# A change to a kernel

A Trainium2 kernel in raw Bass. Each change is traced through the code before it is run; then its result is given, and at the end why.

## The inputs

From the reference program:

~~~python
kernel_name = 'mk_recurrent_d1_jaxref_r8_870a1b'
~~~

The reference program's inputs, by name, type and shape:

~~~text
L0_attn_x: float32 [16, 256, 128]
L0_attn_w_q: float32 [128, 128]
L0_attn_w_k: float32 [8, 128]
L0_attn_w_v: float32 [8, 128]
L0_attn_w_out: float32 [128, 128]
L0_attn_softmax_scale: float32 [1]
L0_ffn_norm_scale: float32 [128]
L0_ffn_gate_w: float32 [128, 8]
L0_ffn_gate_b: float32 [8]
L0_ffn_mlp1_w: float32 [8, 128, 512]
L0_ffn_mlp1_b: float32 [8, 512]
L0_ffn_mlp2_w: float32 [8, 256, 128]
L0_ffn_mlp2_b: float32 [8, 128]
~~~

## The kernel

This version passes the check below. Parts that the changes do not touch are left out, as marked.

~~~python
from contextlib import ExitStack
import math
import numpy as np
import concourse.bass as bass
from concourse import mybir
from concourse.alu_op_type import AluOpType as ALU
ACT = mybir.ActivationFunctionType
F32 = mybir.dt.float32
BF16 = mybir.dt.bfloat16
I32 = mybir.dt.int32
AX = mybir.AxisListType.X
P = 128
B, S, D = 16, 256, 128
HEADS = 16
DK = D // HEADS
TOKENS = B * S
TILES = TOKENS // P
E, INNER, TOPK = 8, 256, 2
LIMIT, ALPHA, EPS = 7.0, 1.702, 1e-5
# ... lines 20 to 22 left out
HU = HEADS // 2
# ... lines 24 to 26 left out
KALL, KTOP = 96, 93
QS = 8
ROWS = 2 * P
# ... lines 30 to 38 left out
PADS = EB // PAD_TILES
CHUNKS = ((0, 2), (2, 2), (4, 4), (8, 4), (12, 4), (16, 4), (20, 4), (24, 4), (28, 4))
KEYS = ((0, 4), (4, 12), (16, 16))
# ... lines 42 to 55 stand in the diff
    return w + 4 if w + 4 < len(CHUNKS) else 0
def ring_items(w):
# ... lines 58 to 61 left out
    items = exps[0] + exps[1]
# ... lines 63 to 65 left out
    if c:
        items += [("xT", c)]
    items += exps[3]
    if c:
        items += [("q", c)]
    if w == RANK_AT:
# ... lines 72 to 77 stand in the diff
    items += exps[6]
    if c:
        items += [("kv", c)]
    if w == KEYS_AT:
        items += [("keys", 1), ("keys", 2)]
    if w in LATE_KEYS_AT:
# ... lines 84 to 91 left out
BEFORE_EXPERTS = len(FIRST_ITEMS) + sum(len(ring_items(w)) for w in range(EXPERTS_W))
RING = FIRST_ITEMS + [item for w in range(LAST_W + 1) for item in ring_items(w)]
RING_NO = {item: i for i, item in enumerate(RING)}
X_BANK = BEFORE_EXPERTS % 3
WIDE_FROM = len(FIRST_ITEMS) + sum(len(ring_items(w)) for w in range(UNITS))
WIDE_BANKS = (3, 4, 5, 6, WIDE_FROM % 3, (WIDE_FROM + 1) % 3, (WIDE_FROM + 2) % 3)
def ring_bank(item):
    i = RING_NO[item]
    return i % 3 if i < WIDE_FROM else WIDE_BANKS[(i - WIDE_FROM) % 7]
# ... lines 101 to 104 left out
def y_bank(v):
    return (X_BANK + 1 + (v + BLOCKS) % 2) % 3
def build(nc, x, wq, w24, wout, nscale, gate_b, w1, b1, w2, b2, scale, out):
    ctx = ExitStack()
    with ctx:
        def sb(name, shape, dt=F32):
            return ctx.enter_context(nc.sbuf_tensor(name, shape, dt))
# ... lines 112 to 118 stand in the diff
        rows = sb("rows", [P, TILES, TOPK, ROW])
        x_all = rows[:, :, :, :].rearrange("p t k c -> p (t k c)")[:, 0:TILES * D].rearrange("p (t d) -> p t d", d=D)
        s_b = sb("s_b", [P, 9, 2 * D])
# ... lines 122 to 131 stand in the diff
        ns_col = sb("ns_col", [P, 1])
        gb_row = sb("gb_row", [P, E])
        sc_col = sb("sc_col", [P, 1])
        ident = sb("ident", [P, P])
        ident_b = sb("ident_b", [P, P], BF16)
        before = sb("before", [P, P], BF16)
        ones_b = sb("ones_b", [P, P], BF16)
# ... lines 139 to 144 left out
        mv = sb("mv", [P, TILES, 2])
        lnb = sb("lnb", [P, 9, TILES])
        rstd, rms = lnb[:, 0, :], lnb[:, 1, :]
        kvg = sb("kvg", [P, TILES, 24])
        k_rows = key_mem[:, :].bitcast(BF16)[:, 0:TILES * KALL].rearrange("p (t c) -> p t c", c=KALL)
# ... lines 150 to 155 stand in the diff
        xnT = early[:, 0:1024].rearrange("p (a c) -> p a c", a=2)
        q_all = early[:, 1024:5120]
# ... lines 158 to 180 left out
        rs = sb("rs", [P, 10, TILES])
        rt = [w2_sb[:, i * TILES * E:(i + 1) * TILES * E] for i in range(8)]
# ... lines 183 to 199 left out
        st6 = scratch[:, 1640:1640 + TILES * 6].rearrange("p (t c) -> p t c", c=6)
        k_rest = scratch[:, 1840:1840 + 16 * DK].rearrange("p (t d) -> p t d", d=DK)
        ps = ctx.enter_context(nc.psum_tensor("ps", [P, 8, 512], F32))
# ... lines 203 to 209 stand in the diff
            xs_in0 xs_in1 xs_in2 xs_in3 xs_in4 xs_in5 xs_in6 xs_in7 xs_in8 xs_in9 xs_in10 xs_in11 w_st0 w_st1 w_st2 w_st3 w_st4 w_st5 w_st6 w_st7 xsT_ps xsT_sb h_ps glu_ok lin_ok top_ok hid_ok y_ps y_ok
            y_out0 y_out1 y_out2 y_out3 y_out4 y_out5 yb_in0 yb_in1 yb_in2 xr_in f1_ok f_ok th_ok gm_ok g_ok so_ok o_ok sd_ok od_ok out_done""".split()
        m = {n: sem(n) for n in names}
        x_in = [m[f"x_in{i}"] for i in range(6)]
        q_w = [m["q_w0"], m["q_w1"]]
# ... lines 215 to 220 left out
        N_WP, N_W = 4, 3
# ... lines 222 to 232 left out
        def keys_for(tile):
            return 1 + max(i for i, (a, n) in enumerate(KEY_BANKS) if a <= tile)
# ... lines 235 to 241 stand in the diff
                if w == EXPERTS_W:
                    for q in range(-1, BLOCKS + 2):
# ... lines 244 to 251 left out
        def _(sp):
            xv = x.rearrange("(t p) d -> p t d", p=P)
            for i, (a, n) in enumerate(((0, 2), (2, 2), (4, 4), (8, 8), (16, 8), (24, 8))):
                if i == 3:
# ... lines 256 to 262 stand in the diff
                sp.dma_start(dst, src).then_inc(m["w_in"], 16)
            def write_q(i):
                if i < 1:
                    sp.wait_ge(m["qd_ok"], 1)
                else:
                    sp.wait_ge(m["qp_ok"], 4 * i)
# ... lines 269 to 308 left out
            def load_weights(q):
                s = q % W_SLOTS
                if q == 0:
                    sp.wait_ge(m["route_ok"], 1)
                    sp.wait_ge(m["qp_ok"], 4 * (len(CHUNKS) - 1))
# ... lines 314 to 319 left out
                sp.dma_start(w1_st[:, s, :], w1[bass.ds(e, 1)].rearrange("a p c -> p (a c)")).then_inc(w_st[s], 16)
            def load_sorted(q):
# ... lines 322 to 326 left out
                if q == 8:
                    sp.wait_ge(m["b1_ps"], 1)
# ... lines 329 to 331 left out
            def first_rows():
                sp.wait_ge(m["scat"], 16 * TOPK * TILES)
# ... lines 334 to 347 left out
            def attend(u, w):
                if w == EXPERTS_W - 1:
# ... lines 350 to 360 stand in the diff
                if 2 <= w < 8:
# ... lines 362 to 376 stand in the diff
                if w in W1_AT:
                    load_weights(W1_AT.index(w))
                for b in range(B):
# ... lines 380 to 391 left out
            sp.wait_ge(m["out_done"], 16 * B)
        @block.gpsimd
        def _(pool):
            gp = nc.gpsimd
            count = [0]
            def link(ins):
                count[0] += 1
                ins.then_inc(m["pool_c"], 1)
                pool.wait_ge(m["pool_c"], count[0])
# ... lines 401 to 403 left out
            gp.tensor_copy(ident_b[:, :], ident[:, :]).then_inc(m["ident_ok"], 1)
            gp.memset(k_rows[:, :, KROWS:KTOP], 0.0)
            gp.memset(k_rows[:, :, KTOP:KALL], 1.0).then_inc(m["krow_in"], 1)
            link(gp.memset(v_all[:, :, :], 0.0))
            gp.memset(v_all[:, :, 16 + DK:16 + DK + 1], 1.0).then_inc(m["v_in"], 1)
            def constants():
# ... lines 410 to 418 left out
                gp.iota(rows[:, :, :, D].bitcast(I32), pattern=[[TOPK * P, TILES], [1, TOPK]], base=0,
                        channel_multiplier=TOPK)
                for i in range(8):
                    gp.memset(pow8[:, i:i + 1], float(8 ** i))
                gp.memset(nt[:, :, :], 0.0)
                gp.memset(scan[:, :, :], 0.0).then_inc(m["const_in"], 1)
# ... lines 425 to 431 stand in the diff
                qv = q_all[:, a * P:(a + n) * P]
                pool.wait_ge(m["q_sb"], i + 1)
                if i >= 2:
                    pool.wait_ge(q_w[r], q_writes(i - 2))
                gp.tensor_copy(q_parts[:, r, 0, 0:c], qv).then_inc(m["qp_ok"], 1)
                pool.wait_ge(m["qp_ok"], done + 1)
                gp.tensor_tensor(q_rest[:, r, 0:c], qv, q_parts[:, r, 0, 0:c], ALU.subtract).then_inc(m["qp_ok"], 1)
                pool.wait_ge(m["qp_ok"], done + 2)
                gp.tensor_copy(q_parts[:, r, 1, 0:c], q_rest[:, r, 0:c]).then_inc(m["qp_ok"], 1)
                pool.wait_ge(m["qp_ok"], done + 3)
                gp.tensor_tensor(q_parts[:, r, 2, 0:c], q_rest[:, r, 0:c], q_parts[:, r, 1, 0:c],
                                 ALU.subtract).then_inc(m["qp_ok"], 1)
            def places():
                pad, src = 16 * E, 0
                pool.wait_ge(m["rank_sb"], 2)
# ... lines 447 to 460 left out
                at = rs[:, 8:10, :].rearrange("p k t -> p (k t)")
                link(gp.tensor_tensor(at, two[:, :, 0], two[:, :, 1], ALU.add))
                gp.tensor_copy(pos_i[:, :, :], rs[:, 8:10, :].rearrange("p k t -> p t k")).then_inc(m["pos_ok"], 1)
                pool.wait_ge(m["pos_ok"], 1)
            def fill_row(t, k):
                gp.tensor_tensor(rows[:, t, k, 0:D], xn_all[:, t, :], rms[:, t:t + 1].to_broadcast([P, D]), ALU.mult
                                 ).then_inc(m["row_ok"], 1)
            def scatter(t, k):
                pool.wait_ge(m["row_ok"], TOPK * t + k + 1)
# ... lines 470 to 486 left out
            for q in range(BLOCKS):
# ... lines 488 to 490 left out
                at = xs_slot(q)[:, :, D:D + 1].bitcast(I32)
# ... lines 492 to 505 left out
            def gated(b):
                pool.wait_ge(m["g_ok"], b + 1)
                pool.wait_ge(m["s_ok"], b + 1)
                gp.tensor_tensor(tokens(xn_all, b), tokens(xn_all, b), s_slot(b), ALU.mult).then_inc(m["so_ok"], 1)
            def add_x(b):
                pool.wait_ge(m["so_ok"], b + 1)
# ... lines 512 to 517 stand in the diff
                    gated(i - 4)
                add_second(i)
                if i >= 4:
                    add_x(i - 4)
            for b in range(B - 4, POOL_OUT):
# ... lines 523 to 525 left out
        def _(act):
            sc = nc.scalar
# ... lines 528 to 533 left out
            def deviation(i):
                a, n = CHUNKS[i]
                act.wait_ge(m["var_ok"], i + 1)
                sc.activation(lnb[:, 3, a:a + n], lnb[:, 2, a:a + n], ACT.Sqrt).then_inc(m["std_ok"], 1)
            def late_roots():
                a = CHUNKS[LATE][0]
                act.wait_ge(m["ms_ok"], 1)
                sc.activation(lnb[:, 3, a:TILES], lnb[:, 2, a:TILES], ACT.Sqrt).then_inc(m["std_ok"], 1)
                sc.activation(lnb[:, 5, :], lnb[:, 4, :], ACT.Sqrt).then_inc(m["rms_ok"], 1)
# ... lines 543 to 548 left out
            def evac_xT(i):
# ... lines 550 to 554 left out
                sc.activation(xnT[:, i % 2, 0:n * P], ps[:, bank, 0:n * P], ACT.Copy).then_inc(m["xT_sb"], 1)
# ... lines 556 to 567 left out
            def evac_keys(i):
# ... lines 569 to 571 left out
                sc.activation(k_stack[0:KALL, a * P:(a + n) * P], ps[0:KALL, bank, :].bitcast(BF16)[:, 0:n * P],
                              ACT.Copy).then_inc(m["kst_sb"], 1)
# ... lines 574 to 607 left out
            def evac_ranks():
                bank = ring_bank(("rank", 0))
                act.wait_ge(m["rank_ps"], 1)
                at = 16 * E + E
                sc.activation(w2_sb[:, 0:512], ps[:, bank, :], ACT.Copy).then_inc(m["rank_sb"], 1)
                act.wait_ge(m["rank_sb"], 1)
                sc.activation(scan[:, 0, at:], w2_sb[:, 0:(TILES - 1) * E], ACT.Copy).then_inc(m["rank_sb"], 1)
            def evac_b1():
                bank = ring_bank(("b1", 0))
                act.wait_ge(m["b1_ps"], 1)
# ... lines 618 to 623 stand in the diff
                if b >= 2:
                    act.wait_ge(m_in[b % 2], 16 * (b // 2))
                sc.activation(m_T[:, b % 2, :], ps[0:6 * HU, bank, 0:S // 2].bitcast(BF16), ACT.Copy).then_inc(m["mT_sb"], 1)
            def evac_o(b):
# ... lines 628 to 630 left out
                sc.activation(o_T[:, :], pv_bank, ACT.Copy).then_inc(m["oT_sb"], 1)
            def evac_onT(b):
# ... lines 633 to 636 left out
                sc.activation(o_nT[:, :], ps[:, bank, 0:S], ACT.Copy).then_inc(m["onT_sb"], 1)
            def evac_s(b):
# ... lines 639 to 642 left out
                sc.activation(s_slot(b), ps[:, bank, 0:2 * D], ACT.Copy, scale=0.5).then_inc(m["s_ok"], 1)
# ... lines 644 to 651 left out
            def exps(u, first, end):
# ... lines 653 to 658 left out
                for k in range(first, end):
                    bank = ring_bank(("exp", CH * u + k))
                    act.wait_ge(m["exp_ps"], CH * u + k + 1)
                    sc.activation(probs[:, u % 2, k, :], ps[:, bank, :], ACT.Exp).then_inc(m["exp_ok"], 1)
            def attend(u, w):
# ... lines 664 to 681 left out
                    evac_q(c)
                if w == RANK_AT:
# ... lines 684 to 689 stand in the diff
                if turned:
                    evac_s((u - 3) // 2)
# ... lines 692 to 694 left out
                if w == KEYS_AT:
# ... lines 696 to 702 left out
                if w == RANK_AT - 1:
                    act.wait_ge(m["e_ok"], 1)
                    sc.activation(rs[:, 5, :], rs[:, 4, :], ACT.Exp).then_inc(m["e_exp"], 1)
# ... lines 706 to 708 left out
            def expert(q):
                if 0 <= q < BLOCKS:
                    if q == 0:
                        act.wait_ge(m["b1_sb"], 2)
                        act.wait_ge(m["pv_ok"], EXPERTS_AT - 1)
# ... lines 714 to 716 left out
                    for c in range(2):
                        for t, i in pieces(q):
                            at = slice(c * ROWS + t * P, c * ROWS + (t + 1) * P)
                            last = sc.activation(glu[:, q % 2, at], ps[:, h_bank(q), at], ACT.Silu, bias=b1_st[:, i, c:c + 1],
                                                 scale=ALPHA)
                        last.then_inc(m["glu_ok"], 1)
                if q == BLOCKS:
                    sc.activation(root1[:, :], ones_f[:, 0:1], ACT.Exp)
                if 0 <= q + 1 < BLOCKS:
# ... lines 726 to 732 left out
                    sc.activation(xT[:, r, :], ps[:, X_BANK, 0:ROWS], ACT.Copy, scale=ns_col[:, 0:1]).then_inc(m["xsT_sb"], 1)
# ... lines 734 to 736 left out
                if 0 <= v < BLOCKS:
# ... lines 738 to 740 left out
                    for t, i in pieces(v):
                        sc.activation(ys[:, v % Y_SLOTS, t, :], ps[:, y_bank(v), t * D:(t + 1) * D],
                                      ACT.Copy, scale=xs_slot(v)[:, t, D + 1:D + 2]).then_inc(m["y_ok"], 1)
            sequence(attend, expert)
        @block.tensor
        def _(pe):
            te = nc.tensor
            pe.wait_ge(m["ident_ok"], 1)
            def ring(item):
                i = RING_NO[item]
                j = i - WIDE_FROM
                if j >= 7:
                    pe.wait_ge(*released(i - 7))
                elif j >= 4:
                    pe.wait_ge(*released(WIDE_FROM - 3 + j - 4))
                elif j >= 0:
                    pe.wait_ge(m["max_ok"], 4 * UNITS)
                elif i >= 3:
# ... lines 759 to 764 stand in the diff
                    pe.wait_ge(m["y_ok"], PIECES)
                return ring_bank(item)
            def turn_keys(i):
                a, n = KEY_BANKS[i]
                bank = ring(("keys", i))
                pe.wait_ge(m["krow_ok"], (1, 2, 2, 3, 3)[i])
                for t in range(n):
                    last = te.transpose(ps[0:KALL, bank, :].bitcast(BF16)[:, t * P:(t + 1) * P],
                                        k_rows[:, a + t, 0:KALL], ident_b[:, :])
                last.then_inc(m["kst_ps"], 1)
            def turn_chunk(i):
# ... lines 776 to 781 left out
                for t in range(n):
                    last = te.transpose(ps[:, bank, t * P:(t + 1) * P], xn_all[:, a + t, :], ident[:, :])
                last.then_inc(m["xT_ps"], 1)
            def queries(i, h):
# ... lines 786 to 795 left out
                last = te.matmul(ps[:, bank, cols], wq_sb[:, :], xnT[:, i % 2, cols], start=True, stop=True)
                if h == 1 or i < 2:
                    last.then_inc(m["q_ps"], 1)
            def keys_values(i):
                n = CHUNKS[i][1]
                bank = ring(("kv", i))
                for t in range(n):
                    last = te.matmul(ps[:, bank, t * 24:(t + 1) * 24], xnT[:, i % 2, t * P:(t + 1) * P],
                                     w24_sb[:, :], start=True, stop=True)
                last.then_inc(m["kv_ps"], 1)
            def scores_exp(u, k):
# ... lines 807 to 814 left out
                at = b * S + tt * P
                te.matmul(ps[:, bank, :], k_stack[0:KALL, at:at + P], qs[0:KALL, u % QS, j * 512:(j + 1) * 512],
                          start=True, stop=True).then_inc(m["exp_ps"], 1)
            def scores_max(u, r):
# ... lines 819 to 821 left out
                if r == 0:
                    pe.wait_ge(qs_in[u % QS], 16 * (u // QS) + 16)
                    pe.wait_ge(m["kst_sb"], keys_for(2 * b + 1))
# ... lines 825 to 829 left out
                for i in range(4):
                    at = (4 * (r % 2) + i) * S + st * P
                    last = te.matmul(ps[:, 3 + 2 * (n % 2) + i // 2, (i % 2) * S:(i % 2 + 1) * S], qs[0:KTOP, u % QS, at:at + P],
                                     k_stack[0:KTOP, b * S:(b + 1) * S], start=True, stop=True)
                last.then_inc(m["max_ps"], 1)
            def values(u, tt):
# ... lines 836 to 841 left out
                for j in range(4):
                    last = te.matmul(pv_bank[32 * j:32 * j + 32, :], v_all[:, 2 * b + tt, 16 - 16 * c:48 - 16 * c],
                                     probs[:, u % 2, 4 * tt + j, :], start=(c == 0 and tt == 0), stop=(c == 1 and tt == 1))
                if tt == 1:
                    last.then_inc(m["pv_ok"], 1)
            def turn_m(b):
                bank = ring(("mT", b))
                pe.wait_ge(m["mpart"], 4 * b + 4)
                for st in range(2):
                    last = te.transpose(ps[0:6 * HU, bank, 0:S // 2].bitcast(BF16)[:, st * P:(st + 1) * P],
                                        m_parts[:, b % 2, st, :, :].rearrange("p i h -> p (i h)"), ident_b[:, :])
                last.then_inc(m["mT_ps"], 1)
            def ranks():
# ... lines 855 to 857 left out
                te.matmul(ps[:, bank, 0:256], ones_b[:, :], oh_b[:, :], start=True, stop=True)
                te.matmul(ps[:, bank, 256:512], before[:, :], oh_b[:, :], start=True, stop=True).then_inc(m["rank_ps"], 1)
            def bias_columns():
                bank = ring(("b1", 0))
                pe.wait_ge(m["hot_ok"], 1)
                pe.wait_ge(m["b1_in"], 16)
# ... lines 864 to 869 stand in the diff
                    for e in range(2):
                        last = te.transpose(pv_bank[:, (2 * st + e) * P:(2 * st + e + 1) * P],
                                            o_T[:, e * S + st * P:e * S + (st + 1) * P], ident[:, :])
                last.then_inc(m["oT_ps"], 1)
            def turn_on(b):
                bank = ring(("onT", b))
                pe.wait_ge(m["on_ok"], b + 1)
                for st in range(2):
                    last = te.transpose(ps[:, bank, st * P:(st + 1) * P],
                                        o_n[:, b % 2, 2 * st:2 * st + 2, :].rearrange("p e c -> p (e c)"), ident[:, :])
                last.then_inc(m["onT_ps"], 1)
            def project(b):
                bank = ring(("s", b))
                if b == 0:
                    pe.wait_ge(m["w_in"], 16 * N_W)
                pe.wait_ge(m["onT_sb"], b + 1)
                for st in range(2):
                    last = te.matmul(ps[:, bank, st * D:(st + 1) * D], o_nT[:, st * P:(st + 1) * P], wout_sb[:, :],
                                     start=True, stop=True)
                last.then_inc(m["s_ps"], 1)
# ... lines 890 to 908 left out
            def attend(u, w):
# ... lines 910 to 928 left out
                    queries(c, 1)
                if w == RANK_AT:
# ... lines 931 to 936 stand in the diff
                scores_exp(u, 5)
                if u == UNITS - 1:
# ... lines 939 to 954 left out
            def expert(q):
                if q == -1:
                    values(EXPERTS_AT - 1, 0)
                    pe.wait_ge(*released(BEFORE_EXPERTS - 3))
                elif q == 0:
                    values(EXPERTS_AT - 1, 1)
                    pe.wait_ge(m["max_ok"], 4 * EXPERTS_W)
# ... lines 962 to 969 stand in the diff
                if q >= 1 and q % 4 == 1 and q // 4 < WORDS:
                    words.append(packed_experts(pe, q // 4))
                if 0 <= q < BLOCKS:
# ... lines 973 to 979 left out
                    for h in range(2):
                        for c in range(2):
                            for t, i in pieces(q):
                                last = te.matmul(ps[:, h_bank(q) + h, c * ROWS + t * P:c * ROWS + (t + 1) * P],
                                                 w1_st[:, i % W_SLOTS, (2 * h + c) * P:(2 * h + c + 1) * P],
                                                 xT[:, r, t * P:(t + 1) * P], start=True, stop=True)
                        last.then_inc(m["h_ps"], 1)
                if 0 <= q + 1 < BLOCKS:
                    pe.wait_ge(xs_in[(q + 1) % X_SLOTS], 16 * ((q + 1) // X_SLOTS) + 16)
                    if q + 1 >= 1:
                        pe.wait_ge(m["xsT_sb"], q + 1)
                    for t, i in pieces(q + 1):
# ... lines 992 to 997 stand in the diff
                        pe.wait_ge(m["y_ok"], 2 * (v - 2) + 2)
                    bank = y_bank(v)
# ... lines 1000 to 1009 stand in the diff
        def _(dve):
            ve = nc.vector
            count = [0]
            def link(ins):
                count[0] += 1
                ins.then_inc(m["dve"], 1)
                dve.wait_ge(m["dve"], count[0])
            def statistics(i):
                a, n = CHUNKS[i]
                dve.wait_ge(x_in[x_dma(i)], 16)
                for t in range(a, a + n):
                    last = ve.bn_stats(st6[:, t, :], xn_all[:, t, :])
                last.then_inc(m["stat"], 1)
                dve.wait_ge(m["stat"], 2 * i + 1)
                for t in range(a, a + n):
                    last = ve.bn_aggr(mv[:, t, :], st6[:, t, :])
                last.then_inc(m["stat"], 1)
                dve.wait_ge(m["stat"], 2 * i + 2)
                ve.tensor_scalar(lnb[:, 2, a:a + n], mv[:, a:a + n, 1], EPS, None, ALU.add).then_inc(m["var_ok"], 1)
# ... lines 1029 to 1038 left out
            def norm(i):
                a, n = CHUNKS[i]
                dve.wait_ge(m["rstd_ok"], i + 1)
                for t in range(a, a + n):
                    ve.tensor_scalar(xn_all[:, t, :], xn_all[:, t, :], mv[:, t, 0:1], lnb[:, 0, t:t + 1],
                                     ALU.subtract, ALU.mult).then_inc(m["xn_ok"], 1)
            def split_q(i):
# ... lines 1046 to 1052 left out
                ve.tensor_tensor(q_parts[:, i % 2, 2, 0:c], q_rest[:, i % 2, 0:c], q_parts[:, i % 2, 1, 0:c],
                                 ALU.subtract).then_inc(m["qd_ok"], 1)
            def key_rows(h):
# ... lines 1056 to 1063 left out
                ve.tensor_copy(v_all[:, a:a + n, 16:16 + DK], kvg[:, a:a + n, E + DK:24]).then_inc(m["v_ok"], 1)
# ... lines 1065 to 1067 left out
                ve.tensor_tensor(part[2], replicated(rest, 3, 2), part[1], ALU.subtract).then_inc(m["krow_ok"], 1)
# ... lines 1069 to 1077 left out
            ve.tensor_scalar(w24_sb[:, 0:E], w24_sb[:, 0:E], ns_col[:, 0:1], None, ALU.mult).then_inc(m["w24_ok"], 1)
# ... lines 1079 to 1087 left out
            def moments():
                dve.wait_ge(m["var_ok"], len(CHUNKS))
                link(ve.reciprocal(lnb[:, 6, :], lnb[:, 2, :]))
                link(ve.tensor_tensor(lnb[:, 7, :], lnb[:, 6, :], mv[:, :, 1], ALU.mult))
                ve.tensor_scalar(lnb[:, 4, :], lnb[:, 7, :], EPS, None, ALU.add).then_inc(m["ms_ok"], 1)
            def late_inverses():
# ... lines 1094 to 1105 stand in the diff
            def t3(i):
                return rt[i].rearrange("p (t e) -> p t e", e=E)
            def over_e(col):
                return replicated(col, E, 2)
            def over_t(row):
                return replicated(row, TILES, 1)
            def best_two():
# ... lines 1113 to 1133 left out
                ve.tensor_tensor(rs[:, 4, :], rs[:, 2, :], rs[:, 0, :], ALU.subtract).then_inc(m["e_ok"], 1)
# ... lines 1135 to 1142 left out
                ve.tensor_tensor(oh_b[:, :], rt[4], rt[5], ALU.add).then_inc(m["oh_ok"], 1)
            def first_places():
                tot = rt[0].rearrange("p (t e) -> p e t", e=E)
                rank = rt[1].rearrange("p (t e) -> p t e", e=E)
                dve.wait_ge(m["const_in"], 1)
                dve.wait_ge(m["rank_sb"], 2)
# ... lines 1149 to 1161 left out
                ve.tensor_tensor(rank, rank, replicated(nt[:, 5, 8:16], TILES, 1), ALU.add).then_inc(m["base_ok"], 1)
            def shares():
                dve.wait_ge(m["e_exp"], 1)
                mark(ve.tensor_scalar(rs[:, 6, :], rs[:, 5, :], 1.0, None, ALU.add))
                yield
                mark(ve.reciprocal(rs[:, 7, :], rs[:, 6, :]))
# ... lines 1168 to 1173 stand in the diff
                ve.tensor_scalar(b1_hot, eid_f[0:E, 0:PIECES], e_col[0:E, 0:1], None, ALU.is_equal).then_inc(m["hot_ok"], 1)
            def block_experts():
                mark(ve.tensor_tensor(cmp_t[:, :, :], replicated(block_no[:, :], E, 2),
                                      replicated(nt[:, 3, 8:16], EB, 1), ALU.is_ge))
                yield
# ... lines 1179 to 1189 left out
            def route(part, times):
                for _ in range(times):
                    dve.wait_ge(m["dve"], count[0])
                    next(routing[part], None)
# ... lines 1194 to 1198 left out
            def normalise(b):
# ... lines 1200 to 1204 left out
                ve.tensor_tensor(o_n[:, r, :, :].rearrange("p i (j d) -> p i j d", j=8), ov[:, :, :, 0:DK],
                                 replicated(inv[:, r, :, :], DK, 3), ALU.mult).then_inc(m["on_ok"], 1)
            def split_m(b, stage):
# ... lines 1208 to 1216 left out
                elif stage == 1:
                    dve.wait_ge(m["mpart"], 4 * b + 1)
                    ve.tensor_tensor(part[1], all_neg, part[0], ALU.subtract).then_inc(m["mpart"], 1)
                    ve.tensor_tensor(rest, all_neg, part[0], ALU.subtract).then_inc(m["mpart"], 1)
                else:
                    dve.wait_ge(m["mpart"], 4 * b + 3)
                    ve.tensor_tensor(part[2], rest, part[1], ALU.subtract).then_inc(m["mpart"], 1)
            def reduce_max(u, r):
# ... lines 1225 to 1229 left out
                ve.tensor_reduce(neg[:, b % 2, st, h:h + 4],
                                 ps[:, 3 + 2 * (n % 2):5 + 2 * (n % 2), :].rearrange("p a (e t) -> p (a e) t", e=2),
                                 AX, ALU.max, negate=True).then_inc(m["max_ok"], 1)
            def gate(i):
# ... lines 1234 to 1239 stand in the diff
                xb = x_all[:, 2 * b:2 * b + 2, :].rearrange("p t d -> p (t d)")
                dve.wait_ge(m["g_ok"], b + 1)
                dve.wait_ge(m["s_ok"], b + 1)
                ve.tensor_tensor(g, g, s_slot(b), ALU.mult).then_inc(m["sd_ok"], 1)
                dve.wait_ge(m["sd_ok"], i + 1)
                dve.wait_ge(m["xr_in"], 128)
                ve.tensor_tensor(xb, xb, g, ALU.add).then_inc(m["od_ok"], 1)
            def attend(u, w):
                for r in range(4):
# ... lines 1249 to 1257 left out
                        moments()
                    if w == 1 and r == 3:
# ... lines 1260 to 1267 stand in the diff
                        normalise(u // 2 - 1)
                    if w == LATE_KEYS_AT[0] - 1 and r == 1:
                        key_rows(2)
                    if w == ROUTE_AT or w == ROUTE_AT + 1 and r < 2 or w == ROUTE_AT + 2 and r < 2:
                        route(0, 2)
                    if w == B1_AT - 1 and r == 1:
# ... lines 1274 to 1279 stand in the diff
                        route(2, 3)
                    if w == RANK_AT + 2 and r >= 1:
                        route(3, 2)
                for i in range(B):
# ... lines 1284 to 1289 left out
            def expert(q):
# ... lines 1291 to 1293 left out
                if q == 0:
                    dve.wait_ge(m["b1_sb"], 2)
                    dve.wait_ge(m["pv_ok"], EXPERTS_AT - 1)
# ... lines 1297 to 1302 left out
                for c in range(2):
                    for t, i in pieces(q):
                        at = slice(c * ROWS + t * P, c * ROWS + (t + 1) * P)
                        last = ve.tensor_scalar(lin[:, r, at], ps[:, h_bank(q) + 1, at], b1_st[:, i, 2 + c:3 + c], 1.0 + LIMIT,
                                                ALU.add, ALU.min)
                    last.then_inc(m["lin_ok"], 1)
                dve.wait_ge(m["glu_ok"], 2 * q + 2)
                ve.tensor_scalar(top[:, r, :], glu[:, r, :], GLU_TOP, 1.0 / ALPHA, ALU.min, ALU.mult).then_inc(m["top_ok"], 1)
                dve.wait_ge(m["top_ok"], q + 1)
                dve.wait_ge(m["lin_ok"], 2 * q + 2)
                if q >= HID:
# ... lines 1314 to 1319 stand in the diff
           L0_ffn_mlp2_b):
    import concourse.bacc as bacc
# ... lines 1322 to 1330 left out
    a["wout"] = np.ascontiguousarray(wo.reshape(D, D).T)
    a["nscale"] = np.ascontiguousarray(L0_ffn_norm_scale)
    a["gate_b"] = np.ascontiguousarray(L0_ffn_gate_b)
    w1 = np.asarray(L0_ffn_mlp1_w).reshape(E, D, INNER, 2)
    a["w1"] = np.ascontiguousarray(w1.transpose(0, 1, 3, 2).reshape(E, D, 2 * INNER))
# ... lines 1336 to 1342 stand in the diff
    args = [nc.dram_tensor(k, v.shape, mybir.dt.from_np(v.dtype), kind="ExternalInput").ap() for k, v in arrays.items()]
    out = nc.dram_tensor("out_0", (TOKENS, D), F32, kind="ExternalOutput").ap()
    build(nc, *args, out)
    res = run_bass_kernel_spmd(nc, [arrays], core_ids=[0])
    return res.results[0]["out_0"].reshape(B, S, D)
~~~

## The check

Each version is built for the chip and then run in the instruction-level simulator with its race detector on. The run must end, and the outputs must be finite and agree with the reference within bounds. A version can fail by a data race, a semaphore race, a deadlock, NaN or inf, wrong values, a read of memory that it has not written, or a refusal by the build. The simulator fills memory that was never written with NaN and refuses most reads of bytes that still belong to an earlier tile. The race detector takes semaphore waits and drains, with what follows from them, as order. Queue order serves between TensorE's matmuls and transposes, except in the row-tile case below; on another engine it does not order a compute instruction's write after an earlier compute instruction's read, whatever the distance. It also counts as data races, when nothing orders them, two engines on one PSUM bank and 32-partition quadrant, reads included; two matmuls from different row tiles of one tiling mode into one bank and quadrant; and two Pool instructions in which different Q7 cores both read or both write the same 16 partitions, the cores being counted from each operand's start partition. A wait on an engine's compute instruction covers its earlier compute instructions. Most reads of SBUF or PSUM bytes last written under another tensor's name are refused, padding included.

## Change 1, to the kernel above

~~~diff
--- before.py
+++ after.py
@@ -42,14 +42,14 @@
 KEY_BANKS = ((0, 4), (4, 8), (12, 4), (16, 8), (24, 8))
 EXPERTS_AT = 21
 LATE = 8
-KEYS_AT, LATE_KEYS_AT, ROUTE_AT, RANK_AT, BIAS_AT = 2, (12, 13), 5, 7, 13
+KEYS_AT, LATE_KEYS_AT, ROUTE_AT, RANK_AT, SHARE_AT = 2, (12, 13), 5, 7, 17
 W1_AT, B1_AT = (15, 16, 17, 18, 19, 20, 21, 22), 16
 POOL_OUT = 14
 def replicated(ap, times, at):
     dims = [list(d) for d in ap.ap]
     return bass.AP(ap.tensor, ap.offset, dims[:at] + [[0, times]] + dims[at:])
 def tanh_step(i):
-    return EXPERTS_AT + 2 + (9 * i) // 16
+    return EXPERTS_AT + 3 + i // 2
 def unit_of(w):
     return max(w - 4, -1)
 def chunk_at(w):
@@ -72,6 +72,8 @@
         items += [("rank", 0)]
     if w == B1_AT:
         items += [("b1", 0)]
+    if w == SHARE_AT:
+        items += [("shares", 0)]
     items += exps[4] + exps[5]
     if turned:
         items += [("s", (u - 3) // 2)]
@@ -112,7 +114,6 @@
         def sem(name):
             return ctx.enter_context(nc.semaphore(name))
         q_dram = nc.dram_tensor("q_dram", [B, 3, P, S], BF16, kind="Internal").ap()
-        bias_dram = nc.dram_tensor("bias_dram", [3, E * D], BF16, kind="Internal").ap()
         sorted_dram = nc.dram_tensor("sorted_dram", [EB * P, ROW], F32, kind="Internal").ap()
         y_dram = nc.dram_tensor("y_dram", [TOPK * TOKENS + PAD_TILES * P, D], F32, kind="Internal").ap()
         xn_all = sb("xn_all", [P, TILES, D])
@@ -122,10 +123,7 @@
         w2_sb = sb("w2_sb", [P, E * 2 * D])
         key_mem = sb("key_mem", [P, 3 * 2 * INNER])
         e_col = sb("e_col", [P, 1])
-        bias_rows = sb("bias_rows", [P, E * D], BF16)
-        bias_in = sb("bias_in", [P, E])
-        bias_rest = sb("bias_rest", [P, E])
-        bias_parts = sb("bias_parts", [P, 3, E], BF16)
+        b2_rows = sb("b2_rows", [P, 4 * D])
         wq_sb = sb("wq_sb", [P, D])
         wout_sb = sb("wout_sb", [P, D])
         w24_sb = sb("w24_sb", [P, 24])
@@ -150,6 +148,9 @@
         b1_st = key_mem[:, 0:PIECES * 4].rearrange("p (q c) -> p q c", c=4)
         b1_T = key_mem[0:E, 512:1024]
         b1_hot = key_mem[0:E, 1024:1024 + PIECES]
+        kvg_flat = kvg[:, :, :].rearrange("p t c -> p (t c)")
+        shares_T = kvg_flat[:, 240:496].rearrange("p (h c) -> p h c", h=2)
+        share_at = kvg_flat[:, 496:752]
         k_stack = sb("k_stack", [P, TOKENS], BF16)
         v_all = sb("v_all", [P, TILES, 48])
         early = sb("early", [P, 7680])
@@ -203,7 +204,7 @@
         pv_bank = ps[:, 7, :]
         names = """x_in0 x_in1 x_in2 x_in3 x_in4 x_in5 wp_in w_in w2_in w24_ok pad_in ident_ok krow_in v_in const_in pad_ok
             qz_in qa_in stat var_ok std_ok rstd_ok ms_ok rms_ok r_ok xn_ok xp_ok xT_ps xT_sb q_ps q_sb kv_ps kv_sb krow_ok kst_ps kst_sb v_ok
-            bias_ok b1_in hot_ok b1_ps b1_sb bias_w bias_r rows_ok dve qd_ok qp_ok q_w0 q_w1
+            b1_in hot_ok b1_ps b1_sb share_ok shT_ps shT_sb b2_ps b2_ok dve qd_ok qp_ok q_w0 q_w1
             qs_in0 qs_in1 qs_in2 qs_in3 qs_in4 qs_in5 qs_in6 qs_in7 nb_ok yb_in3 yb_in4 yb_in5 yb_in6 yb_in7 yb_in8
             max_ps max_ok mpart mT_ps mT_sb m_in0 m_in1 exp_ps exp_ok pv_ok oT_sb oT_ps inv_ok on_ok onT_ps onT_sb s_ps s_ok
             oh_ok rank_ps rank_sb e_ok e_exp base_ok pos_ok p_ok route_ok pool_c row_ok scat
@@ -235,7 +236,7 @@
         def released(i):
             kind, n = RING[i]
             return {"exp": (m["exp_ok"], n + 1), "mT": (m["mT_sb"], n + 1), "onT": (m["onT_sb"], n + 1),
-                    "s": (m["s_ok"], n + 1), "keys": (m["kst_sb"], n + 1), "rank": (m["rank_sb"], 1), "b1": (m["b1_sb"], 2),
+                    "s": (m["s_ok"], n + 1), "keys": (m["kst_sb"], n + 1), "rank": (m["rank_sb"], 1), "b1": (m["b1_sb"], 2), "shares": (m["shT_sb"], 1),
                     "xT": (m["xT_sb"], n + 1), "q": (m["q_sb"], n + 1), "kv": (m["kv_sb"], n + 1)}[kind]
         def sequence(attend, expert):
             for w in range(LAST_W + 1):
@@ -256,7 +257,7 @@
                     sp.wait_ge(m["wp_in"], 16 * N_WP)
                 sp.dma_start(xn_all[:, a:a + n, :], xv[:, a:a + n, :]).then_inc(x_in[i], 16)
             for dst, src in (
-                (bias_in[:, :], b2.rearrange("(p c) -> p c", p=P)),
+                (b2_rows[:, :], b2),
                 (gb_row[:, :], gate_b.rearrange("(a d) -> a d", a=1).to_broadcast([P, E])),
                 (wout_sb[:, :], wout),
             ):
@@ -350,11 +351,11 @@
                     first_rows()
                 if 1 <= u and u + 7 < UNITS:
                     load_q(u + 7)
-                if u == EXPERTS_AT + 1:
+                if u == EXPERTS_AT + 2:
                     for r in range(Y_SLOTS):
                         sp.wait_ge(y_out[r], 16 * sum(len(pieces(q)) for q in range(r, BLOCKS, Y_SLOTS)))
                 for i in range(B):
-                    if EXPERTS_AT + max(1, i // 2) == u:
+                    if EXPERTS_AT + max(2, i // 2) == u:
                         load_y(i)
                 if w % 2 == 0 and 2 <= w <= UNITS:
                     load_m(w // 2 - 1)
@@ -362,15 +363,10 @@
                     write_q(w + 1)
                 if 2 <= w < 2 + PADS:
                     fill_pads(w - 2)
-                if w == BIAS_AT + 2:
-                    sp.wait_ge(m["bias_ok"], 1)
-                    sp.dma_start(bias_dram.rearrange("i (p c) -> p i c", p=P), bias_parts[:, :, :]).then_inc(m["bias_w"], 16)
-                    sp.wait_ge(m["bias_w"], 16)
-                    sp.wait_ge(m["rows_ok"], 1)
-                    sp.dma_start(bias_rows[0:3, :], bias_dram).then_inc(m["bias_r"], 16)
                 if w == 14:
                     sp.wait_ge(m["pos_ok"], 1)
                     sp.wait_ge(m["route_ok"], 1)
+                    sp.wait_ge(m["share_ok"], 1)
                     sp.dma_start(w2_sb[:, :], w2).then_inc(m["w2_in"], 16)
                     sp.wait_ge(m["kst_ps"], len(KEY_BANKS))
                     sp.dma_start(b1_T, b1).then_inc(m["b1_in"], 16)
@@ -425,7 +421,6 @@
                 link(gp.memset(pad_row[:, :, :], 0.0))
                 gp.iota(pad_row[:, :, D:D + 1].bitcast(I32).rearrange("p t a -> p (t a)"), pattern=[[1, PAD_TILES]],
                         base=TOPK * TOKENS, channel_multiplier=PAD_TILES).then_inc(m["pad_ok"], 1)
-                gp.memset(bias_rows[:, :].bitcast(F32), 0.0).then_inc(m["rows_ok"], 1)
             def split_q(i):
                 a, n = CHUNKS[i]
                 r, done, c = i % 2, 4 * (i - 1), n * P
@@ -512,6 +507,7 @@
                 pool.wait_ge(m["xr_in"], 128)
                 gp.tensor_tensor(tokens(x_all, b), tokens(x_all, b), tokens(xn_all, b), ALU.add).then_inc(m["o_ok"], 1)
             pool.wait_ge(m["row_ok"], TOPK * TILES)
+            pool.wait_ge(m["b2_ok"], B)
             for i in range(B):
                 add_first(i)
                 if i >= 4:
@@ -618,6 +614,11 @@
                 halves_of = ps[:, bank, 0:4 * PIECES].rearrange("p (c q) -> p q c", c=4)
                 sc.activation(b1_st[:, :, 0:2], halves_of[:, :, 0:2], ACT.Copy, scale=ALPHA).then_inc(m["b1_sb"], 1)
                 sc.activation(b1_st[:, :, 2:4], halves_of[:, :, 2:4], ACT.Identity, bias=ones_f[:, 0:1]).then_inc(m["b1_sb"], 1)
+            def evac_shares():
+                bank = ring_bank(("shares", 0))
+                act.wait_ge(m["shT_ps"], 1)
+                sc.activation(shares_T[:, :, :], ps[:, bank, 0:2 * P].rearrange("p (h c) -> p h c", h=2), ACT.Copy
+                              ).then_inc(m["shT_sb"], 1)
             def evac_mT(b):
                 bank = ring_bank(("mT", b))
                 act.wait_ge(m["mT_ps"], b + 1)
@@ -684,6 +685,8 @@
                     evac_ranks()
                 if w == B1_AT:
                     evac_b1()
+                if w == SHARE_AT:
+                    evac_shares()
                 exps(u, 4, 6)
                 if w == 2:
                     late_roots()
@@ -759,6 +762,7 @@
                     pe.wait_ge(*released(i - 3))
                 if i == BEFORE_EXPERTS:
                     pe.wait_ge(m["xsT_sb"], BLOCKS)
+                    pe.wait_ge(m["b2_ok"], B)
                 elif i == BEFORE_EXPERTS + 1:
                     pe.wait_ge(m["y_ok"], 2 * BLOCKS - 2)
                 elif i == BEFORE_EXPERTS + 2:
@@ -864,6 +868,22 @@
                 for c in range(4):
                     last = te.matmul(ps[:, bank, c * PIECES:(c + 1) * PIECES], b1_T[:, c * P:(c + 1) * P], b1_hot, start=True, stop=True)
                 last.then_inc(m["b1_ps"], 1)
+            def turn_shares():
+                bank = ring(("shares", 0))
+                pe.wait_ge(m["share_ok"], 1)
+                for h in range(2):
+                    last = te.transpose(ps[:, bank, h * P:(h + 1) * P], share_at[:, h * P:(h + 1) * P], ident[:, :])
+                last.then_inc(m["shT_ps"], 1)
+            def bias_of(k):
+                t = 2 * k
+                g, h, c = (t % 16) // 4, t // 16, (t % 4) // 2
+                if k == 0:
+                    pe.wait_ge(m["shT_sb"], 1)
+                    pe.wait_ge(m["w_in"], 16 * N_W)
+                else:
+                    pe.wait_ge(m["b2_ok"], k)
+                te.matmul(ps[:, X_BANK, ROWS:2 * ROWS], shares_T[32 * g:32 * g + 32, h, :],
+                          b2_rows[32 * g:32 * g + 32, c * 2 * D:(c + 1) * 2 * D], start=True, stop=True).then_inc(m["b2_ps"], 1)
             def turn_o(b):
                 pe.wait_ge(m["oT_sb"], b + 1)
                 for st in range(2):
@@ -931,6 +951,8 @@
                     ranks()
                 if w == B1_AT:
                     bias_columns()
+                if w == SHARE_AT:
+                    turn_shares()
                 scores_exp(u, 4)
                 if u >= 2 and u % 2 == 0:
                     turn_o(u // 2 - 1)
@@ -962,8 +984,6 @@
                 elif q == 2:
                     for i in range(BEFORE_EXPERTS - 2, BEFORE_EXPERTS):
                         pe.wait_ge(*released(i))
-                    pe.wait_ge(m["bias_r"], 16)
-                    pe.wait_ge(m["rows_ok"], 1)
                     pe.wait_ge(m["w2_in"], 16)
                 elif q == BLOCKS + 1:
                     begin(EXPERTS_AT, EXPERTS_W)
@@ -992,6 +1012,8 @@
                         last = te.transpose(ps[:, X_BANK, t * P:(t + 1) * P], xs_slot(q + 1)[:, t, 0:D], ident[:, :])
                     last.then_inc(m["xsT_ps"], 1)
                 v = q - 2
+                if 0 <= v < B:
+                    bias_of(v)
                 if 0 <= v < BLOCKS:
                     pe.wait_ge(m["hid_ok"], v + 1)
                     if v >= 2:
@@ -1000,10 +1022,9 @@
                     for t, i in pieces(v):
                         e = expert_of(pe, words, i)
                         yt = ps[:, bank, t * D:(t + 1) * D]
-                        te.matmul(yt, ones_b[:, :], bias_rows[:, bass.ds(e * D, D)], start=True, stop=False)
                         for c in range(2):
                             last = te.matmul(yt, hid[:, v % HID, c, t * P:(t + 1) * P],
-                                             w2_sb[:, bass.ds(e * 2 * D + c * D, D)], start=False, stop=(c == 1))
+                                             w2_sb[:, bass.ds(e * 2 * D + c * D, D)], start=(c == 0), stop=(c == 1))
                     last.then_inc(m["y_ps"], 1)
             sequence(attend, expert)
         @block.vector
@@ -1094,12 +1115,6 @@
                 root(LATE)
                 dve.wait_ge(m["rms_ok"], 1)
                 ve.reciprocal(rms, lnb[:, 5, :]).then_inc(m["r_ok"], 1)
-            def biases():
-                dve.wait_ge(m["w_in"], 16 * N_W)
-                link(ve.tensor_copy(bias_parts[:, 0, :], bias_in[:, :]))
-                link(ve.tensor_tensor(bias_rest[:, :], bias_in[:, :], bias_parts[:, 0, :], ALU.subtract))
-                link(ve.tensor_copy(bias_parts[:, 1, :], bias_rest[:, :]))
-                ve.tensor_tensor(bias_parts[:, 2, :], bias_rest[:, :], bias_parts[:, 1, :], ALU.subtract).then_inc(m["bias_ok"], 1)
             def mark(ins):
                 count[0] += 1
                 ins.then_inc(m["dve"], 1)
@@ -1168,6 +1183,13 @@
                 yield
                 ve.tensor_copy(rows[:, :, 0, D + 1], rs[:, 7, :]).then_inc(m["p_ok"], 1)
                 ve.tensor_tensor(rows[:, :, 1, D + 1], rs[:, 7, :], rs[:, 5, :], ALU.mult).then_inc(m["p_ok"], 1)
+                mark(ve.tensor_tensor(rs[:, 6, :], rs[:, 7, :], rs[:, 5, :], ALU.mult))
+                yield
+                mark(ve.tensor_tensor(t3(2), t3(4), over_e(rs[:, 7, :]), ALU.mult))
+                yield
+                mark(ve.tensor_tensor(share_at.rearrange("p (t e) -> p t e", e=E), t3(5), over_e(rs[:, 6, :]), ALU.mult))
+                yield
+                ve.tensor_tensor(share_at, share_at, rt[2], ALU.add).then_inc(m["share_ok"], 1)
             def one_hot():
                 dve.wait_ge(m["route_ok"], 1)
                 dve.wait_ge(m["kst_ps"], len(KEY_BANKS))
@@ -1234,6 +1256,11 @@
                 f = xn_all[:, 2 * i:2 * i + 2, :].rearrange("p t d -> p (t d)")
                 dve.wait_ge(m["th_ok"], i + 1)
                 ve.scalar_tensor_tensor(f, th[:, i % 3, :], 1.0, f, ALU.add, ALU.mult).then_inc(m["g_ok"], 1)
+            def add_bias(k):
+                dve.wait_ge(m["b2_ps"], k + 1)
+                dve.wait_ge(m["row_ok"], TOPK * TILES)
+                x2 = xn_all[:, 2 * k:2 * k + 2, :].rearrange("p t d -> p (t d)")
+                ve.tensor_tensor(x2, x2, ps[:, X_BANK, ROWS:2 * ROWS], ALU.add).then_inc(m["b2_ok"], 1)
             def out_tail(b):
                 i = b - POOL_OUT
                 g = xn_all[:, 2 * b:2 * b + 2, :].rearrange("p t d -> p (t d)")
@@ -1260,8 +1287,6 @@
                         key_rows(1)
                     if w == 3 and r == 0:
                         late_inverses()
-                    if w == BIAS_AT and r == 0:
-                        biases()
                     if r == 2 and u % 2 == 0 and u >= 2:
                         invert(u // 2 - 1)
                     if r == 3 and u % 2 == 0 and u >= 2:
@@ -1274,6 +1299,8 @@
                         one_hot()
                     if w == RANK_AT and r == 2:
                         route(1, 3)
+                    if w == LATE_KEYS_AT[0] and r < 3:
+                        route(1, 1)
                     if w == RANK_AT and r == 3:
                         route(2, 6)
                     if w == RANK_AT + 1 and r == 0:
@@ -1314,6 +1341,8 @@
                     dve.wait_ge(m["y_ps"], q - HID + 1)
                 ve.scalar_tensor_tensor(hid[:, q % HID, :, :].rearrange("p c n -> p (c n)"), lin[:, r, :], 1.0 - LIMIT, top[:, r, :],
                                         ALU.max, ALU.mult).then_inc(m["hid_ok"], 1)
+                if 0 <= q - 2 < B:
+                    add_bias(q - 2)
             sequence(attend, expert)
 def kernel(L0_attn_x, L0_attn_w_q, L0_attn_w_k, L0_attn_w_v, L0_attn_w_out, L0_attn_softmax_scale,
            L0_ffn_norm_scale, L0_ffn_gate_w, L0_ffn_gate_b, L0_ffn_mlp1_w, L0_ffn_mlp1_b, L0_ffn_mlp2_w,
@@ -1336,7 +1365,10 @@
     a["b1"] = np.ascontiguousarray(np.asarray(L0_ffn_mlp1_b).reshape(E, 2, P, 2).transpose(0, 3, 1, 2).reshape(E, 2 * INNER))
     w2 = np.asarray(L0_ffn_mlp2_w).reshape(E, 2, P, D)
     a["w2"] = np.ascontiguousarray(w2.transpose(2, 0, 1, 3).reshape(P, E * 2 * D))
-    a["b2"] = np.ascontiguousarray(L0_ffn_mlp2_b).reshape(-1)
+    a["b2"] = np.zeros((4, 4, E, 4, D), np.float32)
+    for t in range(4):
+        a["b2"][:, t, :, t, :] = np.asarray(L0_ffn_mlp2_b)
+    a["b2"] = a["b2"].reshape(P, 4 * D)
     a["scale"] = np.ascontiguousarray(L0_attn_softmax_scale)
     nc = bacc.Bacc("TRN2", target_bir_lowering=False, num_devices=1)
     arrays = {f"in_{k}": v for k, v in a.items()}
~~~

### Trace

1. Hunks in order.
- Constants: BIAS_AT goes, SHARE_AT=17 comes, and tanh_step moves.
- Ring: a ("shares",0) item is added at w=17.
- Buffers: bias_dram, bias_rows, bias_in, bias_rest and bias_parts go. b2_rows [128,512] F32 comes. shares_T and share_at become views of kvg, columns 240:496 and 496:752.
- Semaphores: bias_ok, bias_w, bias_r and rows_ok go. share_ok, shT_ps, shT_sb, b2_ps and b2_ok come.
- released gains "shares".
- SP: b2 is loaded into b2_rows, load_y is later, the bias DMAs go, and the w2 load waits on share_ok.
- Pool: the bias_rows memset goes, and a b2_ok wait stands before add_first.
- ACT: evac_shares. PE: turn_shares, bias_of, and the y matmuls lose the bias matmul.
- DVE: biases goes. shares gains four operations, add_bias is new, and route(1,1) runs at w=12.
- Host: b2 is expanded to [128,512].

2. Removed waits. Are any of bias_ok, bias_w, bias_r or rows_ok still used? The printed waiters in SP and PE and the incrementers in DVE and Pool are all deleted together. N_W stays 3 and the w_in loop still has three entries. Closed.

3. Does the shares generator finish? route(1,3) makes three calls: to the add's yield, to the reciprocal's yield, and then the p_ok pair plus the rs[:, 6, :] mark. At w=12, r=0,1,2 gives three more: rt[2], share_at, and the final add with share_ok. Each call first waits on `count[0]`, so each marked product is complete before it is read. SP's wait at w=14 then has its increment. Closed.

4. Is kvg dead when share_at overwrites it? key_rows(2) runs at w=11, r=1 and reads kvg. At w=12 the call that writes share_at waits on the mark of the rt[2] operation, which was issued after key_rows(2), and a wait covers that engine's earlier instructions. shares_T is written by ACT after shT_ps, which follows share_ok. Whether rt[4] and rt[5] survive until w=12 depends partly on lines left out (1149 to 1161, 1179 to 1189). The SP wait on share_ok does keep the w2 load from overwriting them early.

5. Layout of the bias product. share_at column t*8+e gives, after the half h transpose, row (t%16)*8+e. For k=0: t=0, g=0, h=0, c=0. For k=7: t=14, g=3, h=0, c=1, rows 96:128. For k=15: t=30, g=3, h=1, c=1. The host puts b2 for t%4 in row 32g+8(t%4)+e, column block t%4, zero elsewhere, so columns c*256 to c*256+255 give tiles t and t+1. Output [128,256] fp32 fits columns 256:512. The operands both start at 32g. The values are right.

6. Could PE and DVE wait on each other? bias_of(k) waits b2_ok≥k, raised by add_bias(k-1) in DVE's expert(k+1), which needs b2_ps≥k from PE's expert(k+1). PE's expert(k+2) is later, so there is no cycle.

7. The y matmuls now have `start=(c == 0)`, so each piece opens its own group. The two pieces share a bank but run one after the other, on disjoint columns, and the first group is finished. Clearing the bits leaves its data intact. Closed.

8. X_BANK itself. The bank already holds the sorted-row transposes: PE writes `ps[:, X_BANK, t * P:(t + 1) * P]`, columns 0:256, and ACT reads `ps[:, X_BANK, 0:ROWS]` into xT. bias_of now writes columns 256:512 of the same 2 KiB bank on all four quadrants. The Trainium skill's PSUM page says that two engines on one bank and quadrant collide at any address, reads included, so separate columns do not help. What orders them?

9. By hand, q=2. PE issues `te.transpose(ps[:, X_BANK, ...], xs_slot(3)...)` with xsT_ps, raising it to 4. ACT may now evacuate block 3 from X_BANK. PE's next instruction is bias_of(0), whose waits are `m["shT_sb"], 1` and `m["w_in"], 16 * N_W`, both met long before. Nothing waits for xsT_sb≥4, so the matmul writes X_BANK while ACT reads it.

10. Could ACT instead be held until bias_of is complete? Lines 726 to 732 are left out, but the diff does not touch them, and b2_ps is a new name waited on only in add_bias. After bias_of(0) PE raises y_ps for block 0, which ACT needs for its y copies, placed after the xT evacuation. A later h_ps cannot serve, because PE's expert(3) matmuls read the very xT that this evacuation writes. No printed order exists in either direction.

11. A middle trip, q=8: transposes of block 9, then bias_of(6), whose wait is b2_ok≥6. That count is raised by DVE's add_bias(5) and says nothing of ACT's read of block 9. The pattern holds to q=17, bias_of(15), while q+1 is a block.

12. The DVE side. add_bias(0) reads `ps[:, X_BANK, ROWS:2*ROWS]` once b2_ps≥1. PE's expert(3) then transposes block 4 into X_BANK after `xsT_sb` ≥4, an ACT count. The b2_ok wait comes only inside bias_of(1), after those transposes. So a PE write and a DVE read of the bank are unordered too, as are DVE's read and ACT's read of the next block. The added `b2_ok, B` wait under BEFORE_EXPERTS covers only the ring's later reuse.

13. Row tiles. bias_of(2) uses row group 1 after group 0, but it waits for b2_ok≥2, which follows completion of bias_of(1). That pair is ordered.

14. Weighing. Arithmetic, counts and progress hold on the printed lines. The clear fault is the X_BANK sharing: PE's bias_of(0) against ACT's evacuation of block 3, at q=2, unordered on every schedule, with the DVE read close behind. The race detector should report a PSUM bank conflict before any value is compared.

Verdict before the run: it fails with a data race (chance of passing: 6 in 100).

### Result

The version failed with a data race.

~~~text
PsumBankConflict: PSUM bank conflict (core 0): Activation READ(ps) and the earlier PE WRITE(ps) both use PSUM bank 2, partitions 0-31, and nothing orders them: the earlier instruction is PE instruction #989 and engine Activation is only synchronized with PE instructions through #988.
Prior Instruction I-5158 :  PE Matmult wait:S[w_in]>=48 out=[dt.float32@ps_set+1280:[[4096, 128], [1, 256]]] in=[dt.float32@b2_rows_set:[[512, 32], [1, 256]], dt.float32@kvg_set+240:[[768, 32], [1, 128]]] start_tensor_calc=True stop_tensor_calc=True tile_size=(32, 128) tile_position=(0, 0)  update:S[b2_ps]++1
Current Instruction I-2849 : ACT Activation wait:S[h_ps]>=4 out=[dt.float32@early_set+4352:[[7680, 128], [1, 256]]] in=[dt.float32@ps_set+1024:[[4096, 128], [1, 256]], 0, dt.float32@ns_col_set:[[1, 128], [1, 1]], 0] func=ActivationFunctionType.Copy  update:S[xsT_sb]++1
~~~

## Trying a fix

Steps 8, 9 and 12 found it. PE #989, I-5158, is `bias_of(0)` writing from ps+1280 of bank 2; ACT I-2849 reads block 3 from ps+1024 and knows PE only through #988. A repair needs ACT's `xsT_sb` before each bias product and DVE's `b2_ok` before the next transposes.

~~~diff
--- before.py
+++ after.py
@@ -883,4 +883,5 @@
                 else:
                     pe.wait_ge(m["b2_ok"], k)
+                pe.wait_ge(m["xsT_sb"], k + 4)
                 te.matmul(ps[:, X_BANK, ROWS:2 * ROWS], shares_T[32 * g:32 * g + 32, h, :],
                           b2_rows[32 * g:32 * g + 32, c * 2 * D:(c + 1) * 2 * D], start=True, stop=True).then_inc(m["b2_ps"], 1)
@@ -1009,4 +1010,6 @@
                     if q + 1 >= 1:
                         pe.wait_ge(m["xsT_sb"], q + 1)
+                    if 1 <= q - 2 <= B:
+                        pe.wait_ge(m["b2_ok"], q - 2)
                     for t, i in pieces(q + 1):
                         last = te.transpose(ps[:, X_BANK, t * P:(t + 1) * P], xs_slot(q + 1)[:, t, 0:D], ident[:, :])
~~~

`bias_of(k)` runs at q=k+2, after block k+3 is evacuated, so `xsT_sb` must reach k+4. The next transposes then wait for `b2_ok` k+1, up to 16 at q=18. Bank use becomes a chain of PE, ACT, PE, DVE, PE. Progress looks safe: ACT's evacuation precedes its y copies, and the DVE wait only moves ahead of the transposes. It needs HID of at least 2, likely so. Left-out waits are the main risk. Chance of passing: 85 in 100.

The patched version passed the check.

The pass confirms that the two waits order the bank's uses without a deadlock; no run tested either wait alone, and the patched version was not run on a chip. It cures the fault. PE, y matmuls included, now waits for ACT's evacuation. "the DVE wait only moves" is false: `bias_of` keeps its wait, and q=18 gains one. HID was a guess. A ring slot in `attend`, as `turn_shares` has, may be another place for the bias products.

## Why change 1 failed

The rule that decides the case is on the PSUM page: two engines on one bank and quadrant must be ordered, whatever columns they touch. Before the change `X_BANK` had one writer and one reader here. `xsT_ps` put ACT's read after PE's transposes, and PE's `xsT_sb` wait at q+1 put the next transposes after that read.

A chip is exposed too. The PSUM page measures a TensorE write against a ScalarE read in one bank and quadrant as a `PSUM_COLLISION` when their access streams overlap, with mostly wrong data read.

The trace in hindsight. The forecast was right, and steps 8 and 9 decided it. Step 4 rested partly on left-out lines and said so. Step 10 argued past the left-out lines 726 to 732, and the message confirms its result for ACT. Step 12's second fault, DVE's read against PE's next transposes, was never reported by a run, since the first fault came before it. The patched version closes it with the `b2_ok` wait ahead of the transposes. Its pass also supports steps 3 and 4 for the unchanged share lines.

To carry over. When a change adds a write or a read to a PSUM bank already in use, whatever its columns, check that each new access is ordered, before or after, against every other engine's access to that bank and quadrant, reads included.
